# A change to a kernel

A Trainium2 kernel in raw Bass. Each change is traced through the code before it is run; then its result is given, and at the end why.

## The inputs

From the reference program:

~~~python
kernel_name = 'mk_decoder_preln_d1_seqx_r8_14d6cb'
~~~

The reference program's inputs, by name, type and shape:

~~~text
x: float32 [8, 128, 256]
ctx_2048: float32 [8, 128, 256]
L0_attn_W_dq: float32 [256, 128]
L0_attn_W_uq: float32 [128, 224]
L0_attn_W_qr: float32 [128, 32]
L0_attn_W_dkv: float32 [256, 170]
L0_attn_W_ukv: float32 [170, 480]
L0_attn_W_kr: float32 [256, 32]
L0_attn_W_o: float32 [256, 256]
L0_attn_q_ln_w: float32 [128]
L0_attn_q_ln_b: float32 [128]
L0_attn_kv_ln_w: float32 [170]
L0_attn_kv_ln_b: float32 [170]
L0_xattn_Wh: float32 [2, 128, 128]
L0_xattn_wg_w: float32 [256, 256]
L0_xattn_wo_w: float32 [256, 256]
L0_xattn_gn_gamma: float32 [256]
L0_xattn_gn_beta: float32 [256]
L0_ffn_gate_w: float32 [16, 256]
L0_ffn_w_gate_up: float32 [16, 256, 352]
L0_ffn_w_down: float32 [16, 176, 256]
L0_ffn_shared_gate_up: float32 [256, 704]
L0_ffn_shared_down: float32 [352, 256]
~~~

## The kernel

This version passes the check below. Parts that the changes do not touch are left out, as marked.

~~~python
import numpy as np
import concourse.bass as bass
from concourse import mybir
from contextlib import ExitStack
T = 128
B = 8
D = 256
KD = D // 128
H, DH = 16, 16
HN = 14
NOPE = HN * DH
ROPE = (H - HN) * DH
# ... lines 13 to 17 left out
CH = 4
NC = H // CH
# ... lines 20 to 22 left out
I = 176
# ... lines 24 to 30 left out
RB = 4
PAIRS = B // 2
EARLY = 6
C_ID, C_ROPE, C_HEAD, C_DECAY = 0, 128, 128 + 4 * DH, 128 + 4 * DH + 8
C_IOTA = C_DECAY + XH * T
C_N = C_IOTA + E
R_THR, R_LOW, R_BLK, R_SLOT, R_TOK, R_DUMMY = (int(v) for v in np.cumsum([0, B, E * E, BLOCKS, T, 2 * B]))
R_N = R_DUMMY + BLOCKS
def constants():
    c = np.zeros((128, C_N), np.float32)
    p = np.arange(128)
    c[:, C_ID:C_ID + 128] = np.eye(128)
    freqs = (1.0 / 10000.0 ** (np.arange(0, DH, 2, dtype=np.float32) / DH)).astype(np.float32)
# ... lines 44 to 50 stand in the diff
        decay = decay / np.sqrt(decay.sum(-1))[None, :] / np.sqrt(float(HD))
        c[:, C_DECAY + h * T:C_DECAY + (h + 1) * T] = decay.T
    c[:, C_IOTA:C_IOTA + E] = np.arange(E)
    return c
def routing_constants():
    c = np.zeros((128, R_N), np.float32)
    p = np.arange(128)[:, None]
    c[:, R_THR:R_THR + B] = 128.0 * np.arange(B)
    c[:, R_LOW:R_LOW + E * E] = (np.arange(E)[None, :] < np.arange(E)[:, None]).reshape(1, -1)
    c[:, R_BLK:R_BLK + BLOCKS] = np.arange(BLOCKS)
    c[:, R_SLOT:R_SLOT + T] = np.arange(T)
    c[:, R_TOK:R_TOK + B] = T * np.arange(B)
    c[:, R_TOK + B:R_TOK + 2 * B] = p + 1
    c[:, R_DUMMY:R_DUMMY + BLOCKS] = DUMMY + T * np.arange(BLOCKS) + p + 1
    return c
def bf16_constants():
    p = np.arange(128)
    c = np.concatenate([np.where(p[None, :] <= p[:, None], 0.0, MASKED), p[:, None] < p[None, :]], 1)
    return c.astype(mybir.dt.np(mybir.dt.bfloat16))
def decoder_layer(nc, x, ctx_in, table, table_b, table_r, w_m, w_q, w_kv, w_out, ln_q, ln_kv, wh, wg, wo, gn,
                  gate, w_gu, w_dn, s_gu_d, s_dn_d, out):
    f32, bf16, i32 = mybir.dt.float32, mybir.dt.bfloat16, mybir.dt.int32
    ALU, ACT, AX = mybir.AluOpType, mybir.ActivationFunctionType, mybir.AxisListType
    ctx = ExitStack()
    with ctx:
        def sb(name, shape, dt=f32):
            return ctx.enter_context(nc.sbuf_tensor(name, shape, dt))
# ... lines 78 to 81 left out
        tab = sb("tab", [128, C_N])
        wm_s = sb("wm_s", [128, KD, MW])
        idf = tab[:, C_ID:C_ID + 128]
        tabr = wm_s[:].rearrange("p k n -> p (k n)")[:, 0:R_N]
        tabb = sb("tabb", [128, 2 * 128], bf16)
        maskb, trib = (tabb[:, i * 128:(i + 1) * 128] for i in range(2))
# ... lines 88 to 91 left out
        wout_s = sb("wout_s", [128, KD, D])
        lnq_s = sb("lnq_s", [128, 2])
        lnkv_s = sb("lnkv_s", [KPH, 2, 2])
        wh_s = sb("wh_s", [128, XH, HD])
        wg_s = sb("wg_s", [128, KD, D])
        wo_s = sb("wo_s", [128, KD, D])
        gn_s = sb("gn_s", [128, KD, 2])
        gate_s = sb("gate_s", [128, KD, E])
        gu_s = sb("gu_s", [128, KD, E, 2 * I])
        dn_s = sb("dn_s", [IH, 2, E, D])
        sgu_s = sb("sgu_s", [128, KD, 2 * SI])
        x_s = sb("x_s", [128, B, D])
        x1_s = sb("x1_s", [128, B, D])
# ... lines 105 to 111 stand in the diff
        cqT = sb("cqT", [128, 2, T])
        ckvT = sb("ckvT", [KPH, 2, 2, T])
        qk = sb("qk", [128, 2, 2 * D])
# ... lines 115 to 122 stand in the diff
        o_s = sb("o_s", [128, 2, D])
        oT = sb("oT", [128, 2, KD, T])
        xb = sb("xb", [128, 2, D])
        bxT = sb("bxT", [128, 2, KD, T])
        cs = qx_s[:].rearrange("p b k t -> p (b k t)")[:, 0:B * D].rearrange("p (b d) -> p b d", b=B)
        cT = pr_s[:].rearrange("p r h t -> p (r h t)").rearrange("p (h j t) -> p h j t", h=XH, j=4)
        st = sb("st", [128, 2, 6])
        ag = sb("ag", [128, 2, 2, 2])
        ve = sb("ve", [128, 2, 2, 1])
        rs = sb("rs", [128, 2, 2, 1])
        agp = sb("agp", [128, 2, 2, 2, 2])
        vep = sb("vep", [128, 2, 2, 2])
        rsp = sb("rsp", [128, 2, 2, 2])
# ... lines 136 to 140 left out
        bank = [ctx.enter_context(nc.psum_tensor(f"bank{i}", [128, 512], f32)) for i in range(8)]
# ... lines 142 to 151 left out
        (pe_x_T, pe_latents, pe_latents_T, pe_keys_values, pe_queries, pe_qk_T, pe_scores, pe_probs_T,
         pe_weighed, pe_attn_T, pe_attn_out, pe_x1_T, pe_cross_queries, pe_cross_scores) = [sem(n) for n in (
            "pe_x_T pe_latents pe_latents_T pe_keys_values pe_queries pe_qk_T pe_scores pe_probs_T pe_weighed "
            "pe_attn_T pe_attn_out pe_x1_T pe_cross_queries pe_cross_scores").split()]
        pe_gates, act_gates = sem("pe_gates"), sem("act_gates")
        pe_ctx_T, pe_ctx_keys, pe_ctx_values = sem("pe_ctx_T"), sem("pe_ctx_keys"), sem("pe_ctx_values")
        chain = sem("chain")
        (dve_x_var, dve_x_normed, dve_queries, dve_masked, dve_row_max, dve_x1, dve_x1_var,
         dve_x1_normed, dve_latents_var, dve_latents_normed, dve_attn_normed) = [sem(n) for n in (
            "dve_x_var dve_x_normed dve_queries dve_masked dve_row_max dve_x1 dve_x1_var dve_x1_normed "
            "dve_latents_var dve_latents_normed dve_attn_normed").split()]
        (act_exp, act_keys_values, act_attn_T, act_x_T, act_qk_T, act_probs_T, act_x1_T,
         act_cross_queries, act_latents, act_ctx_T, act_ctx_keys, act_ctx_values) = [sem(n) for n in (
            "act_exp act_keys_values act_attn_T act_x_T act_qk_T act_probs_T act_x1_T act_cross_queries "
            "act_latents act_ctx_T act_ctx_keys act_ctx_values").split()]
        (pool_x_rstd, pool_latents_rstd, pool_x1_rstd, pool_keys_spread) = [sem(n) for n in (
            "pool_x_rstd pool_latents_rstd pool_x1_rstd pool_keys_spread").split()]
# ... lines 169 to 181 left out
        dma_gathered = [sem(f"dma_gathered{i}") for i in range(RB)]
        dma_scattered = [sem(f"dma_scattered{i}") for i in range(RB)]
# ... lines 184 to 189 left out
        def carve(t, cols):
            flat, at = t
            t[1] = at + cols
            return flat[:, at:at + cols]
        scr = [sc_s[:].rearrange("p r h t -> p (r h t)"), 0]
        prr = [pr_s[:].rearrange("p r h t -> p (r h t)"), 0]
        ptr = [prT[:].rearrange("p r h t -> p (r h t)"), 0]
        qtr = [qkT[:].rearrange("p r h t -> p (r h t)"), 0]
        qkr = [qk[:].rearrange("p r t -> p (r t)"), 0]
        aT = carve(scr, XH * T).rearrange("p (h t) -> p h t", h=XH)
        atmp = carve(scr, XH * T).rearrange("p (h t) -> p h t", h=XH)
# ... lines 201 to 207 left out
        lg = carve(qtr, B * E).rearrange("p (t e) -> p t e", t=B)
        ex = carve(qtr, B * E).rearrange("p (t e) -> p t e", t=B)
        prob = carve(qtr, B * E).rearrange("p (t e) -> p t e", t=B)
        s8 = sb("s8", [128, 8, B])
        oh = carve(qtr, 2 * B * E).rearrange("p (k t e) -> p k t e", k=2, t=B)
        t128 = carve(qtr, 2 * B * E).rearrange("p (k t e) -> p k t e", k=2, t=B)
        ohp = carve(qkr, 2 * B * E).rearrange("p (k t e) -> p k t e", k=2, t=B)
        mb = sb("mb", [128, B, E], bf16)
        cmp = carve(qkr, E * E).rearrange("p (a b) -> p a b", a=E)
        nb = sb("nb", [128, 3, E])
        posi = sb("posi", [128, 3, 2 * B], i32)
        posf = sb("posf", [128, 3, 2 * B])
        bcmp = carve(qkr, BLOCKS * E)[0:1, :].rearrange("p (a b) -> p a b", a=BLOCKS)
        be = sb("be", [1, 2, BLOCKS])
        bei = sb("bei", [1, BLOCKS], i32)
        shared_bank = [(6, 7), (3, 1)]
# ... lines 224 to 232 stand in the diff
        num_b = carve(qxr, 2 * B * BLOCKS).bitcast(bf16).rearrange("p (f n b) -> p f n b", f=2, n=2 * B)
        bx = carve(qxr, RB * D).rearrange("p (r n) -> p r n", r=RB)
        yg = [half.rearrange("p (r k d) -> p r k d", r=B // 2, k=2) for half in
              (cv_s[:].rearrange("p b h e -> p (b h e)"), gu_s[:].rearrange("p k e n -> p (k e n)")[:, 0:B * D])]
        yg = [yg[t // (B // 2)][:, t % (B // 2)] for t in range(B)]
        bs = carve(prr, 2 * I).rearrange("p (r n) -> p r n", r=2)
        bh = carve(prr, 2 * I).rearrange("p (r n) -> p r n", r=2)
        bhT = carve(ptr, 4 * T)[0:IH, :].rearrange("p (r k t) -> p r k t", r=2, k=2)
        idx = ptr[0][:, ptr[1]:].bitcast(i32)[:, 0:2 * BLOCKS].rearrange("p (k b) -> p k b", k=2)
        ids = ptr[0][:, ptr[1] + 64:ptr[1] + 64 + 4 * BLOCKS].rearrange("p (k b) -> p k b", k=4)
        def xpart(b):
            return [i for i, (lo, hi) in enumerate(XPARTS) if lo <= b < hi][0]
        block = ctx.enter_context(nc.Block())
        @block.sync
        def _(sp):
            xv = x.rearrange("b p d -> p b d")
            cv = ctx_in.rearrange("b p d -> p b d")
            sp.dma_start(x_s[:, 0:1, :], xv[:, 0:1, :]).then_inc(ld_x[0], 16)
            sp.dma_start(tab[:, C_ID:C_ID + 128], table[:, C_ID:C_ID + 128]).then_inc(ld_identity, 16)
            sp.dma_start(wm_s[:], w_m.rearrange("(k p) n -> p k n", p=128)).then_inc(ld_w_m, 16)
            sp.dma_start(cs[:, 0:4, :], cv[:, 0:4, :]).then_inc(ld_ctx0, 16)
            sp.dma_start(wh_s[:], wh.rearrange("h p n -> p h n")).then_inc(ld_wh, 16)
            sp.dma_start(tab[:, C_ROPE:], table[:, C_ROPE:]).then_inc(ld_table, 16)
            sp.dma_start(x_s[:, 1:3, :], xv[:, 1:3, :]).then_inc(ld_x[1], 16)
            sp.dma_start(wq_s[:], w_q).then_inc(ld_w_q, 16)
            sp.dma_start(tabb[:], table_b).then_inc(ld_table_b, 16)
            sp.dma_start(wkv_s[:], w_kv.rearrange("(k p) n -> p k n", p=KPH)).then_inc(ld_w_kv, 16)
            sp.dma_start(lnq_s[:], ln_q).then_inc(ld_ln, 16)
            sp.dma_start(lnkv_s[:], ln_kv.rearrange("(k p) n -> p k n", p=KPH)).then_inc(ld_ln, 16)
            sp.dma_start(x_s[:, 3:8, :], xv[:, 3:8, :]).then_inc(ld_x[2], 16)
            sp.dma_start(cs[:, 4:8, :], cv[:, 4:8, :]).then_inc(ld_ctx1, 16)
            sp.dma_start(wout_s[:], w_out.rearrange("(k p) n -> p k n", p=128)).then_inc(ld_w_out, 16)
            sp.dma_start(wg_s[:], wg.rearrange("(k p) n -> p k n", p=128)).then_inc(ld_wg_wo, 16)
            sp.dma_start(wo_s[:], wo.rearrange("(k p) n -> p k n", p=128)).then_inc(ld_wg_wo, 16)
            sp.dma_start(gn_s[:], gn.rearrange("(k p) n -> p k n", p=128)).then_inc(ld_wg_wo, 16)
            sp.dma_start(gate_s[:], gate.rearrange("(k p) n -> p k n", p=128)).then_inc(ld_gate, 16)
            sp.dma_start(sgu_s[:], s_gu_d.rearrange("(k p) n -> p k n", p=128)).then_inc(ld_shared, 16)
            for k in range(KD):
                for e in range(0, E, 4):
                    sp.dma_start(gu_s[:, k, e:e + 4, :],
                                 w_gu[e:e + 4, k * 128:(k + 1) * 128, :].rearrange("e p n -> p e n")).then_inc(ld_gate_up, 16)
            for k in range(2):
                for e in range(0, E, 8):
                    sp.dma_start(dn_s[:, k, e:e + 8, :],
# ... lines 277 to 283 stand in the diff
                sp.wait_ge(dve_ffn_in, q + 1)
                sp.dma_start(ffn_in[2 * q * T:2 * (q + 1) * T, :].rearrange("(b p) d -> p b d", b=2),
                             x1_s[:, 2 * q:2 * q + 2, :]).then_inc(dma_ffn_in, 16)
            for r in range(RB):
                sp.wait_ge(dma_scattered[r], 16 * len(range(r, BLOCKS, RB)))
            for t in range(B):
                sp.dma_start(yg[t],
                             expert_out[0:SLOTS, :].rearrange("(k b p) d -> b p k d", k=2, b=B)[t]).then_inc(dma_token_outputs[t], 16)
            sp.wait_ge(dma_out, 16 * B)
        @block.gpsimd
        def _(pool):
            nc.gpsimd.memset(halfpow[:], -0.5).then_inc(set_pool, 1)
            nc.gpsimd.memset(v_s[:, :, :, DH:DH + 1], 1.0).then_inc(set_pool, 1)
            pool.wait_ge(set_pool, 2)
            def rsqrt(kind, b, ready, done):
                pool.wait_ge(ready, b + 1)
                nc.gpsimd.tensor_tensor(rs[:, kind, b % 2, :], ve[:, kind, b % 2, :], halfpow[:, 0:1],
                                        ALU.pow).then_inc(done, 1)
            def rsqrt_latent(b):
                pool.wait_ge(dve_latents_var, b + 1)
                nc.gpsimd.tensor_tensor(rs2[:, b % 2, :], ve2[:, b % 2, :], halfpow[:], ALU.pow).then_inc(pool_latents_rstd, 1)
            def expand(b, g):
                pool.wait_ge(act_qk_T, b + 1)
                if b >= 2:
# ... lines 308 to 315 stand in the diff
            for i in range(-2, B + 2):
                if tiles(i - 2):
                    rsqrt(LX1, i - 2, dve_x1_var, pool_x1_rstd)
                if tiles(i + 2):
                    rsqrt_latent(i + 2)
                if tiles(i + 1):
                    expand(i + 1, 0)
                if 0 < i + 3 < B:
                    rsqrt(LX, i + 3, dve_x_var, pool_x_rstd)
                if tiles(i + 1):
                    expand(i + 1, 1)
            def rsqrt_pair(kind, q, ready, done):
                pool.wait_ge(ready, q + 1)
                nc.gpsimd.tensor_tensor(rsp[:, kind, q % 2, :], vep[:, kind, q % 2, :], halfpow[:], ALU.pow).then_inc(done, 1)
            def gate_mix(q):
# ... lines 331 to 334 left out
                nc.gpsimd.tensor_tensor(zT[q % 2][:], qx_s[:, 2 * q:2 * q + 2, 0:KD, :].rearrange("p b k t -> p k b t"),
                                        yT[q % 2][:], ALU.mult).then_inc(pool_gated, 1)
# ... lines 337 to 349 left out
            for f in range(2):
                last = nc.gpsimd.tensor_tensor(
                    num_b[:, f].rearrange("p (k t) b -> p k t b", k=2), num.rearrange("p (k t) b -> p k t b", k=2),
                    tabr[:, R_TOK + f * B:R_TOK + (f + 1) * B].unsqueeze(1).unsqueeze(3).to_broadcast([128, 2, B, BLOCKS]),
                    ALU.mult)
            last.then_inc(pool_block_numbers, 1)
            LAG = RB + 3
            pool.wait_ge(dma_ffn_in, 16 * PAIRS)
            pool.wait_ge(dve_rows, 1)
            for i in range(BLOCKS + LAG):
                if i < BLOCKS:
                    if i >= RB:
                        pool.wait_ge(pe_block_T, i - RB + 1)
                    pool.indirect_dma_start(bx[:, i % RB, :], None, ffn_in[:],
                                            bass.IndirectOffsetOnAxis(ap=idx[:, 0, i:i + 1], axis=0)).then_inc(dma_gathered[i % RB], 16)
                k = i - LAG
                if k >= 0:
                    pool.wait_ge(dve_expert_out, k + 1)
                    pool.indirect_dma_start(expert_out[:], bass.IndirectOffsetOnAxis(ap=idx[:, 1, k:k + 1], axis=0),
                                            by[:, k % RB, :], None).then_inc(dma_scattered[k % RB], 16)
        @block.tensor
        def _(pe):
            mm, tr = nc.tensor.matmul, nc.tensor.transpose
# ... lines 373 to 379 left out
            def front_project(b):
# ... lines 381 to 383 left out
                for k in range(KD):
                    last = mm(bank[4][:, 0:MW], xT[:, b % 2, k, :], wm_s[:, k, :], start=k == 0, stop=k == KD - 1)
# ... lines 386 to 393 left out
            def keys_values(b):
                pe.wait_ge(act_latents, b + 1)
                if b >= 3:
                    pe.wait_ge(act_attn_T, b - 2)
                for k in range(2):
                    last = mm(bank[3][:, 0:NOPE + D], ckvT[:, b % 2, k, :], wkv_s[:, k, :], start=k == 0, stop=k == 1)
                last.then_inc(pe_keys_values, 1)
                mm(bank[4][:, 0:QW], cqT[:, b % 2, :], wq_s[:], start=True, stop=True).then_inc(pe_queries, 1)
            def qk_transpose(b):
                pe.wait_ge(dve_queries, b + 1)
                pe.wait_ge(act_keys_values, b + 1)
                pe.wait_ge(act_x_T, min(b + 2, B))
# ... lines 406 to 423 stand in the diff
                    pe.wait_ge(act_probs_T, n)
                for h in range(CH):
                    last = tr(bank[2][:, h * T:(h + 1) * T], pr_s[:, n % 2, h, :], idf)
                last.then_inc(pe_probs_T, 1)
            def weigh_values(n):
                b, c = n // NC, n % NC
                pe.wait_ge(act_probs_T, n + 1)
                if c == 0 and b >= 1:
                    pe.wait_ge(dve_attn_normed, b)
                for h in range(CH):
                    hh = c * CH + h
                    last = mm(bank[6][:, hh * (DH + 1):(hh + 1) * (DH + 1)], prT[:, n % 2, h, :],
                              v_s[:, b % 3, hh, :], start=True, stop=True)
                last.then_inc(pe_weighed, 1)
            def out_bank(b):
                return bank[3] if b < B - 1 else bank[0]
            def out_transpose(b):
# ... lines 441 to 443 left out
                if b == B - 1:
                    pe.wait_ge(dve_masked, NC * B)
# ... lines 446 to 448 left out
            def out_project(b):
                pe.wait_ge(act_attn_T, b + 1)
                pe.wait_ge(act_keys_values, min(b + 4, B))
                for k in range(KD):
                    last = mm(out_bank(b)[:, 0:D], oT[:, b % 2, k, :], wout_s[:, k, :], start=k == 0, stop=k == KD - 1)
# ... lines 454 to 459 left out
            def cross_queries(b):
                pe.wait_ge(act_x1_T, b + 1)
                pe.wait_ge(act_qk_T, min(b + 4, B))
                if b == B - 1:
                    pe.wait_ge(dve_masked, NC * B)
                for h in range(XH):
                    last = mm(bank[5 if b < B - 1 else 1][:, h * T:(h + 1) * T], wh_s[:, h, :], qx_s[:, b, XH + h, :],
                              start=True, stop=True)
                last.then_inc(pe_cross_queries, 1)
            def cross_scores(b):
                pe.wait_ge(act_cross_queries, b + 1)
                for h in range(XH):
                    last = mm(bank[7][:, h * T:(h + 1) * T], ck_s[:, h, b, :], qx_s[:, b, h, :],
                              start=b == 0 and h == 0, stop=b == B - 1, skip_group_check=True)
                last.then_inc(pe_cross_scores, 1)
            def ctx_part(g, step):
# ... lines 476 to 481 left out
                if step == 1:
                    pe.wait_ge(ld_wh, 16)
                    for h in range(XH):
                        pe.wait_ge(act_ctx_T, XH * g + h + 1)
                        if g:
                            pe.wait_ge(act_ctx_values, 2)
                        mm(bank[h][:], wh_s[:, h, :], cT[:, h, :, :], start=True, stop=True).then_inc(pe_ctx_keys, 1)
                if step == 2:
                    pe.wait_ge(act_ctx_keys, XH * (g + 1))
                    for j in range(4):
                        for h in range(XH):
                            last = mm(bank[1 + j // 2][:, (j % 2) * D + h * HD:(j % 2) * D + (h + 1) * HD],
# ... lines 494 to 496 left out
            def gates(q, m):
                if q < 2 and m == 0:
                    pe.wait_ge(act_gates, 1) if q else pe.wait_ge(dve_queries, B)
                if q == 3 and m == 0:
                    pe.wait_ge(act_cross_queries, B - 1)
                for k in range(KD):
                    last = mm(bank[gate_bank[q]][:, 2 * m * T:2 * (m + 1) * T], wg_s[:, k, m * 128:(m + 1) * 128],
                              qx_s[:, 2 * q:2 * q + 2, XH + k, :], start=k == 0, stop=k == KD - 1)
                if m == KD - 1:
                    last.then_inc(pe_gates, 1)
            def cross_residual(q):
                if q == 0:
                    pe.wait_ge(act_x1_T, B - 1)
                if q >= 2:
                    pe.wait_ge(act_x2, q - 1)
                mm(bank[cross_bank[q % 2]][:], idf, x1_s[:, 2 * q:2 * q + 2, :].rearrange("p b d -> p (b d)"),
# ... lines 513 to 520 stand in the diff
                    weigh_values(n - 3)
            pe.wait_ge(ld_identity, 16)
            front_transpose(0)
            pe.wait_ge(ld_w_m, 16)
            front_project(0)
            ctx_part(0, 0)
            ctx_part(0, 1)
            latent_transpose(0)
            ctx_part(0, 2)
            pe.wait_ge(ld_w_q, 16)
            pe.wait_ge(ld_w_kv, 16)
            front_transpose(1)
            keys_values(0)
            ctx_part(1, 0)
            front_project(1)
            qk_transpose(0)
            ctx_part(1, 1)
            latent_transpose(1)
            ctx_part(1, 2)
            pe.wait_ge(ld_table_b, 16)
            pe.wait_ge(act_ctx_keys, 4)
            for i in range(B):
# ... lines 543 to 548 stand in the diff
                if tiles(i + 2):
                    front_transpose(i + 2)
                if i == 0:
                    pe.wait_ge(act_ctx_values, 4)
                attention(NC * i + 1)
                if tiles(i - 2):
# ... lines 555 to 560 stand in the diff
                if tiles(i - 2):
                    cross_transpose(i - 2)
                if tiles(i - 3):
                    cross_scores(i - 3)
                if i == B - 2:
                    gates(0, 0)
                attention(NC * i + 3)
                if i == B - 2:
                    gates(0, 1)
                if i == B - 1:
                    gates(1, 0)
                if tiles(i - 1):
                    out_transpose(i - 1)
# ... lines 574 to 578 left out
            attention(NC * B)
            attention(NC * B + 1)
            attention(NC * B + 2)
# ... lines 582 to 595 left out
            def cross_mix(q):
                pe.wait_ge(dve_decayed, 1)
                o = bank[mix_bank[q]][:].rearrange("p (b h e) -> p b h e", b=2, h=XH)
                for h in range(XH):
                    last = mm(o[:, :, h, :], aT[:, h, :], cv_s[:, 2 * q:2 * q + 2, h, :],
# ... lines 601 to 610 left out
            def cross_out(q):
                pe.wait_ge(pool_gated, q + 1)
                for b in range(2):
                    for k in range(KD):
                        last = mm(bank[cross_bank[q % 2]][:, b * D:(b + 1) * D], zT[q % 2][:, k, b, :], wo_s[:, k, :],
# ... lines 616 to 626 left out
            def router(q):
                pe.wait_ge(act_ffn_in_T, q + 1)
                for b in (2 * q, 2 * q + 1):
                    for k in range(KD):
                        last = mm(bank[5][:, b * E:(b + 1) * E], xfT[:, k, b, :], gate_s[:, k, :],
                                  start=k == 0, stop=k == KD - 1)
                last.then_inc(pe_logits, 1)
            def shared_gate(b):
                pe.wait_ge(act_ffn_in_T, b // 2 + 1)
                pe.wait_ge(dve_shared_hidden, b - 1) if b >= 2 else pe.wait_ge(act_x2, (b + 1) * PAIRS // 2)
                for k in range(KD):
                    last = mm(bank[shared_bank[b % 2][0]][:, 0:SI], xfT[:, k, b, :], sgu_s[:, k, 0:SI],
                              start=k == 0, stop=k == KD - 1)
                last.then_inc(pe_shared_gate, 1)
            def shared_up(b):
                for k in range(KD):
                    last = mm(bank[shared_bank[b % 2][1]][:, 0:SI], xfT[:, k, b, :], sgu_s[:, k, SI:2 * SI],
# ... lines 644 to 652 left out
            def shared_down(b):
# ... lines 654 to 656 left out
                for k in range(3):
                    r = min(128, SI - k * 128)
                    last = mm(bank[0][:, 0:D], shT[0:r, b % 2, k, :], sdn_s[0:r, k, :], start=k == 0, stop=k == 2)
                last.then_inc(pe_shared_down, 1)
            def count_pairs():
# ... lines 662 to 664 left out
                for t in range(B - 1):
                    mm(rank[:, (t + 1) * E:].rearrange("p (t e) -> p t e", e=E), onesb[:],
                       mb[:, t:t + 1, :].to_broadcast([128, B - 1 - t, E]), start=t == 0, stop=False,
                       skip_group_check=True)
                mm(rank, trib, mb[:].rearrange("p t e -> p (t e)"), start=False, stop=True, skip_group_check=True)
                for t in range(B):
                    last = mm(bank[2][:, B * E:(B + 1) * E], onesb[:], mb[:, t, :], start=t == 0, stop=t == B - 1)
                last.then_inc(pe_counts, 1)
            def slot_table():
                pe.wait_ge(dve_slot_hot, 1)
                pe.wait_ge(pool_block_numbers, 1)
                for k in range(2):
                    for t in range(B):
                        for f in range(2):
                            last = mm(bank[5][:, k * BLOCKS:(k + 1) * BLOCKS], hot[:, k * B + t, :],
# ... lines 680 to 695 left out
            def expert_up(i, par, e):
# ... lines 697 to 699 left out
                for k in range(KD):
                    last = mm(bank[2 + par][:, 0:2 * I], bxT[:, par, k, :], gu_s[:, k, bass.ds(e, 1), :],
                              start=k == 0, stop=k == KD - 1)
                last.then_inc(pe_expert_up, 1)
            def expert_down(i, par, e):
                pe.wait_ge(act_hidden_T, i + 1)
                for k in range(2):
                    last = mm(bank[4 + par][:, 0:D], bhT[:, par, k, :], dn_s[:, k, bass.ds(e, 1), :],
                              start=k == 0, stop=k == 1)
                last.then_inc(pe_expert_down, 1)
            expert_reg = [pe.alloc_register(f"expert{j}") for j in range(RB)]
# ... lines 711 to 714 left out
            def step(i, j, nth):
                par = j % 2
                block_transpose((j + 3) % RB, nth + (j + 3) // RB, i + 1)
                expert_up(i, par, expert((j + 2) % RB))
                read_expert(i + 1, (j + 3) % RB)
                hidden_transpose(i - 1, 1 - par)
                expert_down(i - 2, par, expert(j % RB))
# ... lines 722 to 773 left out
            FULL = (BLOCKS - 3) // RB
            with pe.Fori(0, FULL) as nth:
                for j in range(RB):
                    step(nth * RB + (j + 2), j, nth)
            for i in range(RB * FULL + 2, BLOCKS - 1):
                step(i, i - 2 - RB * FULL, FULL)
            i = BLOCKS - 1
            expert_up(i, i % 2, expert(i % RB))
            hidden_transpose(i - 1, 1 - i % 2)
            expert_down(i - 2, i % 2, expert((i - 2) % RB))
            hidden_transpose(i, i % 2)
            expert_down(i - 1, 1 - i % 2, expert((i - 1) % RB))
            pe.wait_ge(dve_expert_out, i - 1)
            expert_down(i, i % 2, expert(i % RB))
# ... lines 788 to 790 left out
                if b + 1 < B:
                    shared_gate(b + 1)
                pe.wait_ge(dve_expert_out, BLOCKS)
                shared_transpose(b)
                if b + 1 < B:
                    shared_up(b + 1)
                shared_down(b)
        @block.scalar
        def _(act):
            copy = lambda o, i: nc.scalar.activation(o, i, ACT.Copy)
            def exps(n):
                act.wait_ge(dve_row_max, n + 1)
# ... lines 803 to 810 stand in the diff
                if b >= 2:
                    act.wait_ge(pe_qk_T, b - 1)
                if b >= 3:
                    act.wait_ge(pe_weighed, NC * (b - 2))
                copy(qk[:, b % 2, D:D + NOPE], bank[3][:, 0:NOPE])
                copy(v_s[:, b % 3, :, 0:DH], bank[3][:, NOPE:NOPE + D].rearrange("p (h d) -> p h d", h=H)).then_inc(act_keys_values, 1)
            def ot_out(b):
                act.wait_ge(pe_attn_T, b + 1)
                if b >= 2:
                    act.wait_ge(pe_attn_out, b - 1)
                copy(oT[:, b % 2, :, :].rearrange("p k t -> p (k t)"), bank[3 if b < B - 1 else 0][:, 0:D]).then_inc(act_attn_T, 1)
            def xT_out(b):
# ... lines 823 to 826 left out
            def qkT_out(b):
                act.wait_ge(pe_qk_T, b + 1)
                if b >= 2:
                    act.wait_ge(pe_scores, NC * (b - 1))
                    act.wait_ge(pool_keys_spread, 2 * (b - 1))
                copy(qkT[:, b % 2, :, :].rearrange("p k t -> p (k t)"), bank[5][:, 0:4 * T]).then_inc(act_qk_T, 1)
            def prT_out(n):
                act.wait_ge(pe_probs_T, n + 1)
                if n >= 2:
                    act.wait_ge(pe_weighed, n - 1)
# ... lines 837 to 850 left out
            def latents_out(b):
# ... lines 852 to 854 left out
                nc.scalar.activation(cqT[:, b % 2, :], bank[4][:, 0:T], ACT.Identity, scale=lnq_s[:, 0:1], bias=lnq_s[:, 1:2])
                for k in range(2):
                    last = nc.scalar.activation(ckvT[:, b % 2, k, :], bank[4][0:KPH, (k + 1) * T:(k + 2) * T],
                                                ACT.Identity, scale=lnkv_s[:, k, 0:1], bias=lnkv_s[:, k, 1:2])
                last.then_inc(act_latents, 1)
            def ctx_out(g, step):
# ... lines 861 to 870 left out
                if step == 2:
                    for j in range(2):
                        act.wait_ge(pe_ctx_values, 2 * g + j + 1)
                        copy(cv_s[:, 4 * g + 2 * j:4 * g + 2 * j + 2, :, :].rearrange("p j h t -> p (j h t)"),
                             bank[1 + j][:]).then_inc(act_ctx_values, 1)
            tiles = lambda b: 0 <= b < B
            def attention(n):
                if 0 <= n - 2 < NC * B:
                    prT_out(n - 2)
                if 0 <= n < NC * B:
# ... lines 881 to 894 left out
            for i in range(B):
                attention(NC * i)
# ... lines 897 to 900 left out
                attention(NC * i + 1)
                attention(NC * i + 2)
# ... lines 903 to 906 left out
                if i >= 0:
                    prT_out(NC * i + 1)
# ... lines 909 to 912 left out
                exps(NC * i + 3)
# ... lines 914 to 917 left out
            attention(NC * B)
            attention(NC * B + 1)
# ... lines 920 to 927 left out
            def yT_out(q):
# ... lines 929 to 931 left out
                for k in range(KD):
                    last = nc.scalar.activation(yT[q % 2][:, k, :, :].rearrange("p b t -> p (b t)"),
                                                bank[2][:, 2 * k * T:2 * (k + 1) * T],
                                                ACT.Identity, scale=gn_s[:, k, 0:1], bias=gn_s[:, k, 1:2])
# ... lines 936 to 947 left out
            def shT_out(b):
# ... lines 949 to 951 left out
                copy(shT[:, b % 2, 0:2, :].rearrange("p k t -> p (k t)"), bank[4][:, 0:2 * T])
                copy(shT[0:SI - 256, b % 2, 2, :], bank[4][0:SI - 256, 2 * T:3 * T]).then_inc(act_shared_T, 1)
# ... lines 954 to 967 left out
            nc.scalar.activation(ex, lg, ACT.Exp).then_inc(act_router_exp, 1)
# ... lines 969 to 1005 left out
        def _(dve):
# ... lines 1007 to 1011 left out
                dve.wait_ge(chain, count[0])
            def variance(kind, b, src, eps, done):
                link(V.bn_stats(st[:, 0, :], src))
                link(V.bn_aggr(ag[:, kind, b % 2, :], st[:, 0, :]))
                V.tensor_scalar_add(ve[:, kind, b % 2, :], ag[:, kind, b % 2, 1:2], eps).then_inc(done, 1)
            def normalize(kind, b, o, src):
                return V.tensor_scalar(o, src, ag[:, kind, b % 2, 0:1], rs[:, kind, b % 2, :], ALU.subtract, ALU.mult)
            def x_variance(b):
                dve.wait_ge(ld_x[xpart(b)], 16)
                variance(LX, b, x_s[:, b, :], LN_EPS, dve_x_var)
            def x_normalize(b):
                dve.wait_ge(pool_x_rstd, b + 1)
# ... lines 1024 to 1038 stand in the diff
                V.tensor_tensor(dst, t[:, 0:ROPE], t[:, ROPE:2 * ROPE], ALU.add).then_inc(done, 1)
            def q_out(b):
                dve.wait_ge(pe_queries, b + 1)
                if b >= 2:
                    dve.wait_ge(pe_qk_T, b - 1)
                link(V.tensor_copy(qk[:, b % 2, 0:NOPE], bank[4][:, 0:NOPE]))
                rope(b % 2, 0, bank[4][:, NOPE:NOPE + 2 * ROPE], qk[:, b % 2, NOPE:D], dve_queries)
            def latent_variance(b):
                dve.wait_ge(pe_latents, b + 1)
                V.bn_stats(st[:, 0, :], bank[4][:, 0:QP])
                link(V.bn_stats(st[:, 1, :], bank[4][:, QP:QP + KP]))
                V.bn_aggr(ag2[:, b % 2, 0, :], st[:, 0, :])
                link(V.bn_aggr(ag2[:, b % 2, 1, :], st[:, 1, :]))
                V.tensor_scalar_add(ve2[:, b % 2, :], ag2[:, b % 2, :, 1], LN_EPS).then_inc(dve_latents_var, 1)
            def latent_normalize(b):
# ... lines 1054 to 1057 left out
                for j, (lo, hi) in enumerate(((0, QP), (QP, QP + KP))):
                    V.tensor_scalar(lat[:, b % 2, lo:hi], bank[4][:, lo:hi], ag2[:, b % 2, j, 0:1],
                                    rs2[:, b % 2, j:j + 1], ALU.subtract, ALU.mult)
                rope(b % 2, 1, bank[4][:, QP + KP:MW], qk[:, b % 2, D + NOPE:2 * D], dve_latents_normed)
            def out_normalize(b):
                o = bank[6][:, 0:H * (DH + 1)].rearrange("p (h d) -> p h d", h=H)
                dve.wait_ge(pe_weighed, NC * (b + 1))
                link(V.reciprocal(rden[:, b % 2, :], o[:, :, DH]))
                if b >= 2:
                    dve.wait_ge(pe_attn_T, b - 1)
                V.tensor_tensor(o_s[:, b % 2, :].rearrange("p (h d) -> p h d", h=H), o[:, :, 0:DH],
                                rden[:, b % 2, :].unsqueeze(2).to_broadcast([128, H, DH]), ALU.mult).then_inc(dve_attn_normed, 1)
            def residual_attention(b):
                dve.wait_ge(pe_attn_out, b + 1)
                V.tensor_tensor(x1_s[:, b, :], bank[3 if b < B - 1 else 0][:, 0:D], x_s[:, b, :], ALU.add).then_inc(dve_x1, 1)
                dve.wait_ge(dve_x1, b + 1)
                variance(LX1, b, x1_s[:, b, :], LN_EPS, dve_x1_var)
            def x1_normalize(b):
                dve.wait_ge(pool_x1_rstd, b + 1)
                if b >= 2:
                    dve.wait_ge(pe_x1_T, b - 1)
                normalize(LX1, b, xb[:, b % 2, :], x1_s[:, b, :]).then_inc(dve_x1_normed, 1)
            V.memset(onesb[:], 1.0).then_inc(set_ones, 1)
            x_variance(0)
            x_normalize(0)
# ... lines 1083 to 1109 stand in the diff
            x1_normalize(B - 2)
            out_normalize(B - 1)
            residual_attention(B - 1)
            x1_normalize(B - 1)
            dve.wait_ge(pe_cross_scores, B)
            link(V.tensor_tensor(atmp, bank[7][:, 0:XH * T].rearrange("p (h t) -> p h t", h=XH),
                                 tab[:, C_DECAY:C_DECAY + XH * T].rearrange("p (h t) -> p h t", h=XH), ALU.mult))
            link(V.scalar_tensor_tensor(aT, atmp, -1.0, atmp, ALU.mult, ALU.max))
            V.tensor_scalar_max(aT, aT, 1.0).then_inc(dve_decayed, 1)
            def variance_pair(kind, q, src, eps, done):
                V.bn_stats(st[:, 0, :], src[:, 0, :])
                link(V.bn_stats(st[:, 1, :], src[:, 1, :]))
                V.bn_aggr(agp[:, kind, q % 2, 0, :], st[:, 0, :])
                link(V.bn_aggr(agp[:, kind, q % 2, 1, :], st[:, 1, :]))
                V.tensor_scalar_add(vep[:, kind, q % 2, :], agp[:, kind, q % 2, :, 1], eps).then_inc(done, 1)
            def normalize_pair(kind, q, o, src):
                for b in range(2):
                    last = V.tensor_scalar(o[:, b, :], src[:, b, :], agp[:, kind, q % 2, b, 0:1],
                                           rsp[:, kind, q % 2, b:b + 1], ALU.subtract, ALU.mult)
# ... lines 1129 to 1148 left out
            def shared_mul(b):
# ... lines 1150 to 1153 left out
                V.tensor_tensor(sh[:, b % 2, :], bank[shared_bank[b % 2][1]][:, 0:SI], sg[:, b % 2, :],
                                ALU.mult).then_inc(dve_shared_hidden, 1)
# ... lines 1156 to 1174 left out
            iota = tab[:, C_IOTA:C_IOTA + E].unsqueeze(1).to_broadcast([128, B, E])
            wide = lambda s: s.unsqueeze(2).to_broadcast([128, B, E])
# ... lines 1177 to 1180 left out
            link(V.reduce_max(s8[:, 4, :], logits, AX.X))
            V.tensor_tensor(lg, logits, wide(s8[:, 4, :]), ALU.subtract).then_inc(dve_logits, 1)
            dve.wait_ge(act_router_exp, 1)
            link(V.reduce_sum(s8[:, 5, :], ex, AX.X))
            link(V.reciprocal(s8[:, 6, :], s8[:, 5, :]))
            link(V.tensor_tensor(prob, ex, wide(s8[:, 6, :]), ALU.mult))
            def best(k):
                link(V.reduce_max(top_w[k], prob, AX.X))
                link(V.tensor_tensor(t128[:, 0], prob, wide(top_w[k]), ALU.is_lt))
                link(V.scalar_tensor_tensor(t128[:, 1], t128[:, 0], float(E), iota, ALU.mult, ALU.add))
                link(V.tensor_reduce(top_i[k], t128[:, 1], op=ALU.min, axis=AX.X))
# ... lines 1192 to 1194 left out
            link(V.scalar_tensor_tensor(prob, oh[:, 0], -2.0, prob, ALU.mult, ALU.add))
# ... lines 1196 to 1202 left out
            link(V.tensor_tensor(c, bank[2][:, B * E:(B + 1) * E].unsqueeze(2).to_broadcast([128, E, B]),
                                 tabr[:, R_THR:R_THR + B].unsqueeze(1).to_broadcast([128, E, B]), ALU.is_gt))
            link(V.reduce_sum(nb[:, 0, :], c, AX.X))
            link(V.tensor_tensor(cmp, nb[:, 0, :].unsqueeze(1).to_broadcast([128, E, E]),
                                 tabr[:, R_LOW:R_LOW + E * E].rearrange("p (a b) -> p a b", a=E), ALU.mult))
            link(V.reduce_sum(nb[:, 1, :], cmp, AX.X))
            link(V.tensor_scalar_mul(nb[:, 2, :], nb[:, 1, :], float(T)))
            shared_add(1)
            link(V.tensor_tensor(t128[:, 0], bank[2][:, 0:B * E].rearrange("p (t e) -> p t e", e=E),
                                 nb[:, 2, :].unsqueeze(1).to_broadcast([128, B, E]), ALU.add))
            link(V.tensor_tensor(ohp, t128[:, 0:1].to_broadcast([128, 2, B, E]), oh, ALU.mult))
            link(V.reduce_sum(posf[:, 0, :], ohp.rearrange("p k t e -> p (k t) e"), AX.X))
# ... lines 1215 to 1220 left out
            V.tensor_tensor(num, tabr[:, R_BLK:R_BLK + BLOCKS].unsqueeze(1).to_broadcast([128, 2 * B, BLOCKS]),
                                 posf[:, 2, :].unsqueeze(2).to_broadcast([128, 2 * B, BLOCKS]), ALU.is_equal).then_inc(dve_block_hot, 1)
            V.tensor_tensor(hot, tabr[:, R_SLOT:R_SLOT + T].unsqueeze(1).to_broadcast([128, 2 * B, T]),
                            posf[:, 1, :].unsqueeze(2).to_broadcast([128, 2 * B, T]), ALU.is_equal).then_inc(dve_slot_hot, 1)
            shared_mul(4)
            shared_add(3)
            link(V.tensor_tensor(bcmp, nb[0:1, 1, :].unsqueeze(1).to_broadcast([1, BLOCKS, E]),
                                 tabr[0:1, R_BLK:R_BLK + BLOCKS].unsqueeze(2).to_broadcast([1, BLOCKS, E]), ALU.is_le))
            link(V.reduce_sum(be[:, 0, :], bcmp, AX.X))
# ... lines 1230 to 1234 left out
            link(V.tensor_scalar(ids[:, 2, :], ids[:, 0, :], 0.0, float(B * T), ALU.is_gt, ALU.mult))
            V.tensor_scalar(idx[:, 0, :], ids[:, 1, :], -1.0, 0.0, ALU.add, ALU.max)
            link(V.scalar_tensor_tensor(ids[:, 3, :], ids[:, 1, :], 0.0, tabr[:, R_DUMMY:R_DUMMY + BLOCKS],
                                        ALU.is_equal, ALU.mult))
# ... lines 1239 to 1248 left out
            def h_mul(i, par, first=False):
# ... lines 1250 to 1252 left out
                V.tensor_tensor(bh[:, par, :], bank[2 + par][:, I:2 * I], bs[:, par, :], ALU.mult).then_inc(dve_hidden, 1)
            def y_out(i, par, slot, nth):
                dve.wait_ge(pe_expert_down, i + 1)
                if not (isinstance(i, int) and i < RB):
                    dve.wait_ge(dma_scattered[slot], 16 * nth)
                V.tensor_copy(by[:, slot, :], bank[4 + par][:, 0:D]).then_inc(dve_expert_out, 1)
# ... lines 1259 to 1263 left out
            for i in range(2, RB + 2):
# ... lines 1265 to 1267 left out
            FULL = (BLOCKS - 3 - RB) // RB
            with dve.Fori(0, FULL) as n:
                for j in range(RB):
                    i = n * RB + (j + RB + 2)
# ... lines 1272 to 1274 left out
            for i in range(RB * (FULL + 1) + 2, BLOCKS + 2):
# ... lines 1276 to 1279 left out
                y_out(i - 2, i % 2, (i - 2) % RB, (i - 2) // RB)
            shared_mul(EARLY)
            shared_mul(EARLY + 1)
            for t in range(0, B, 2):
# ... lines 1284 to 1288 left out
                for k in range(2):
                    for u in (t, t + 1):
                        dve.wait_ge(dve_first_sum, u + 1) if k else dve.wait_ge(dma_token_outputs[u], 16)
                        V.scalar_tensor_tensor(x_s[:, u, :], yg[u][:, k, :], top_w[k][:, u:u + 1], x_s[:, u, :],
                                               ALU.mult, ALU.add).then_inc(dve_second_sum if k else dve_first_sum, 1)
def kernel(**inputs):
# ... lines 1295 to 1299 left out
    def swapped(w):
        return w.reshape(w.shape[0], -1, 2, DH // 2)[:, :, ::-1, :].reshape(w.shape)
# ... lines 1302 to 1334 left out
~~~

## The check

Each version is built for the chip and then run in the instruction-level simulator with its race detector on. The run must end, and the outputs must be finite and agree with the reference within bounds. A version can fail by a data race, a semaphore race, a deadlock, NaN or inf, wrong values, a read of memory that it has not written, or a refusal by the build. The simulator fills memory that was never written with NaN and refuses most reads of bytes that still belong to an earlier tile.

## Change 1, to the kernel above

~~~diff
--- before.py
+++ after.py
@@ -44,7 +44,7 @@
     ang = p.astype(np.float32)[:, None] * freqs[None, :]
     cos, sin = np.cos(ang), np.sin(ang)
     c[:, C_ROPE:C_ROPE + 4 * DH] = np.concatenate([cos, cos, cos, cos, -sin, sin, -sin, sin], 1)
-    c[:, C_HEAD:C_HEAD + 8] = p[:, None] // DH == np.arange(8)[None, :]
+    c[:, C_HEAD:C_HEAD + CH] = (p[:, None] // DH) % CH == np.arange(CH)[None, :]
     for h in range(XH):
         expo = (p[None, :] - p[:, None]).astype(np.float64)
         decay = np.where(expo <= 0, (1.0 - 2.0 ** (-5.0 - h)) ** expo, 0.0)
@@ -105,7 +105,7 @@
         qx_s = sb("qx_s", [128, B, 4, T])
         ck_s = sb("ck_s", [128, XH, B, T])
         cv_s = sb("cv_s", [128, B, XH, HD])
-        kbd = sb("kbd", [128, 2, 2, 8, T])
+        kbd = sb("kbd", [128, 2, 2, CH, T])
         xh = sb("xh", [128, 2, D])
         xT = sb("xT", [128, 2, KD, T])
         lat = sb("lat", [128, 2, QP + KP])
@@ -115,8 +115,8 @@
         rope_t = sb("rope_t", [128, 2, 2, 2 * ROPE])
         v_s = sb("v_s", [128, 3, H, DH + 1])
         qkT = sb("qkT", [128, 2, 4, T])
-        mx = sb("mx", [128, 2, CH])
-        sc_s = sb("sc_s", [128, 2, CH, T])
+        mx = sb("mx", [128, 4, CH])
+        sc_s = sb("sc_s", [128, 4, CH, T])
         pr_s = sb("pr_s", [128, 2, CH, T])
         prT = sb("prT", [128, 2, CH, T])
         rden = sb("rden", [128, 2, H])
@@ -224,9 +224,9 @@
         spare = [kbd[:].rearrange("p a g h t -> p (a g h t)"), 0]
         sg = carve(spare, 2 * SI).rearrange("p (r n) -> p r n", r=2)
         sh = carve(spare, 2 * SI).rearrange("p (r n) -> p r n", r=2)
-        shT = carve(spare, 6 * T).rearrange("p (r k t) -> p r k t", r=2, k=3)
-        sdn_s = carve(spare, 3 * D).rearrange("p (k n) -> p k n", k=3)
-        by = carve(spare, RB * D).rearrange("p (r n) -> p r n", r=RB)
+        shT = sb("shT", [128, 2, 3, T])
+        sdn_s = v_s[:].rearrange("p r h d -> p (r h d)")[:, 0:3 * D].rearrange("p (k n) -> p k n", k=3)
+        by = scr[0][:, 2 * CH * T:2 * CH * T + RB * D].rearrange("p (r n) -> p r n", r=RB)
         qxr = [qx_s[:].rearrange("p b k t -> p (b k t)"), 0]
         hot = carve(qxr, B * T).bitcast(bf16).rearrange("p (n t) -> p n t", n=2 * B)
         num = carve(qxr, 2 * B * BLOCKS).rearrange("p (n b) -> p n b", n=2 * B)
@@ -277,7 +277,7 @@
                                  w_dn[e:e + 8, k * IH:(k + 1) * IH, :].rearrange("e p n -> p e n")).then_inc(ld_down, 16)
             sp.wait_ge(pe_latents, B)
             sp.dma_start(tabr, table_r).then_inc(ld_table_r, 16)
-            sp.wait_ge(pe_scores, NC * B)
+            sp.wait_ge(pe_weighed, NC * B)
             sp.dma_start(sdn_s[:, 0:2, :], s_dn_d[0:256, :].rearrange("(k p) n -> p k n", p=128)).then_inc(ld_shared, 16)
             sp.dma_start(sdn_s[0:SI - 256, 2, :], s_dn_d[256:SI, :]).then_inc(ld_shared, 16)
             for q in range(PAIRS):
@@ -308,8 +308,8 @@
                     pool.wait_ge(pe_scores, NC * (b - 2) + 2 * (g + 1))
                 nc.gpsimd.tensor_tensor(
                     kbd[:, b % 2, g, :, :],
-                    qkT[:, b % 2, 2 + g, :].unsqueeze(1).to_broadcast([128, 8, T]),
-                    tab[:, C_HEAD:C_HEAD + 8].unsqueeze(2).to_broadcast([128, 8, T]), ALU.mult).then_inc(pool_keys_spread, 1)
+                    qkT[:, b % 2, 2 + g, :].unsqueeze(1).to_broadcast([128, CH, T]),
+                    tab[:, C_HEAD:C_HEAD + CH].unsqueeze(2).to_broadcast([128, CH, T]), ALU.mult).then_inc(pool_keys_spread, 1)
             rsqrt(LX, 0, dve_x_var, pool_x_rstd)
             pool.wait_ge(ld_table, 16)
             tiles = lambda b: 0 <= b < B
@@ -406,18 +406,17 @@
                 for k in range(4):
                     last = tr(bank[5][:, k * T:(k + 1) * T], qk[:, b % 2, k * 128:(k + 1) * 128], idf)
                 last.then_inc(pe_qk_T, 1)
-            def scores(n):
-                b, c = n // NC, n % NC
-                g = c // 2
-                if c == 0:
+            def score_pair(m):
+                b, g = m // 2, m % 2
+                if g == 0:
                     pe.wait_ge(act_qk_T, b + 1)
-                if c % 2 == 0:
-                    pe.wait_ge(pool_keys_spread, 2 * b + g + 1)
-                if n >= 2:
-                    pe.wait_ge(dve_masked, n - 1)
-                h0 = (c % 2) * CH
-                o = bank[n % 2][:].rearrange("p (h k) -> p h k", h=CH)
-                mm(o, qkT[:, b % 2, g, :], kbd[:, b % 2, g, h0:h0 + CH, :], start=True, stop=True).then_inc(pe_scores, 1)
+                pe.wait_ge(pool_keys_spread, m + 1)
+                if m >= 1:
+                    pe.wait_ge(dve_masked, 2 * m)
+                for half in range(2):
+                    rows = slice(64 * half, 64 * half + 64)
+                    o = bank[half][:].rearrange("p (h k) -> p h k", h=CH)
+                    mm(o, qkT[rows, b % 2, g, :], kbd[rows, b % 2, g, :, :], start=True, stop=True).then_inc(pe_scores, 1)
             def prob_transpose(n):
                 pe.wait_ge(act_exp, n + 1)
                 if n >= 1:
@@ -513,8 +512,6 @@
                    start=True, stop=False, skip_group_check=True)
             tiles = lambda b: 0 <= b < B
             def attention(n):
-                if 0 <= n < NC * B:
-                    scores(n)
                 if 0 <= n - 2 < NC * B:
                     prob_transpose(n - 2)
                 if 0 <= n - 3 < NC * B:
@@ -543,6 +540,7 @@
                 if i == 2:
                     pe.wait_ge(ld_w_out, 16)
                     pe.wait_ge(ld_wg_wo, 48)
+                score_pair(2 * i)
                 attention(NC * i)
                 if tiles(i + 1):
                     keys_values(i + 1)
@@ -555,6 +553,7 @@
                     out_project(i - 2)
                 if tiles(i + 2):
                     front_project(i + 2)
+                score_pair(2 * i + 1)
                 attention(NC * i + 2)
                 if tiles(i + 1):
                     qk_transpose(i + 1)
@@ -803,8 +802,8 @@
                 if n >= 2:
                     act.wait_ge(pe_probs_T, n - 1)
                 for h in range(CH):
-                    last = nc.scalar.activation(pr_s[:, n % 2, h, :], sc_s[:, n % 2, h, :], ACT.Exp,
-                                                bias=mx[:, n % 2, h:h + 1])
+                    last = nc.scalar.activation(pr_s[:, n % 2, h, :], sc_s[:, n % 4, h, :], ACT.Exp,
+                                                bias=mx[:, n % 4, h:h + 1])
                 last.then_inc(act_exp, 1)
             def kv_out(b):
                 act.wait_ge(pe_keys_values, b + 1)
@@ -1024,15 +1023,16 @@
                 if b >= 2:
                     dve.wait_ge(pe_x_T, b - 1)
                 normalize(LX, b, xh[:, b % 2, :], x_s[:, b, :]).then_inc(dve_x_normed, 1)
-            def mask_max(n):
+            def mask(n):
                 s = bank[n % 2][:].rearrange("p (h k) -> p h k", h=CH)
                 dve.wait_ge(pe_scores, n + 1)
-                if n >= 2:
-                    dve.wait_ge(act_exp, n - 1)
-                V.scalar_tensor_tensor(sc_s[:, n % 2, :, :], s, DH ** -0.5, maskb.unsqueeze(1).to_broadcast([128, CH, T]),
+                if n >= 4:
+                    dve.wait_ge(act_exp, n - 3)
+                V.scalar_tensor_tensor(sc_s[:, n % 4, :, :], s, DH ** -0.5, maskb.unsqueeze(1).to_broadcast([128, CH, T]),
                                        ALU.mult, ALU.add).then_inc(dve_masked, 1)
+            def row_max(n):
                 dve.wait_ge(dve_masked, n + 1)
-                V.tensor_reduce(mx[:, n % 2, :], sc_s[:, n % 2, :, :], op=ALU.max, axis=AX.X, negate=True).then_inc(dve_row_max, 1)
+                V.tensor_reduce(mx[:, n % 4, :], sc_s[:, n % 4, :, :], op=ALU.max, axis=AX.X, negate=True).then_inc(dve_row_max, 1)
             def rope(par, which, src, dst, done):
                 t = rope_t[:, par, which, :]
                 link(V.tensor_tensor(t, src, tab[:, C_ROPE:C_ROPE + 2 * ROPE], ALU.mult))
@@ -1083,27 +1083,28 @@
             dve.wait_ge(ld_table, 16)
             dve.wait_ge(ld_table_b, 16)
             tiles = lambda b: 0 <= b < B
-            def chunk(n):
-                if 0 <= n < NC * B:
-                    mask_max(n)
+            def pair(m):
+                if m >= 0:
+                    mask(2 * m)
+                    mask(2 * m + 1)
+                    row_max(2 * m)
+                    row_max(2 * m + 1)
             for i in range(-2, B):
-                chunk(NC * i)
+                pair(2 * i)
                 if 0 < i + 2 < B:
                     x_normalize(i + 2)
                 if tiles(i + 1):
                     q_out(i + 1)
-                chunk(NC * i + 1)
                 if tiles(i - 2):
                     residual_attention(i - 2)
                     x1_normalize(i - 2)
-                chunk(NC * i + 2)
+                pair(2 * i + 1)
                 if tiles(i + 2):
                     latent_variance(i + 2)
                 if tiles(i - 1):
                     out_normalize(i - 1)
                 if tiles(i + 2):
                     latent_normalize(i + 2)
-                chunk(NC * i + 3)
                 if 0 < i + 3 < B:
                     x_variance(i + 3)
             residual_attention(B - 2)
~~~

### Trace

1. The hunks in order.
- Constants: `C_HEAD` now fills CH=4 columns with `(p // DH) % CH`; columns 4 to 7 stay zero.
- `kbd` shrinks from `[128,2,2,8,T]` to `[128,2,2,4,T]`.
- `mx` and `sc_s` grow from 2 to 4 slots.
- `shT` becomes its own tensor, `sdn_s` moves onto `v_s`, and `by` moves to columns 1024.. of `sc_s`. `sg` and `sh` stay on `kbd`.
- Sync: the `sdn_s` load waits on `pe_weighed` 32 instead of `pe_scores` 32.
- Pool: `expand` makes 4 blocks.
- PE: `scores(n)` becomes `score_pair(m)`, two matmuls with K=64 into banks 0 and 1. It leaves `attention` and is called before `attention(4i)` and `attention(4i+2)`.
- ACT: `exps` reads slots n%4.
- DVE: `mask_max` splits into `mask` and `row_max`; `chunk` becomes `pair(2i)` and `pair(2i+1)`.

2. Head mask. Does a pair give the right scores? Group g holds 8 heads of 16 rows. Rows 0-63 have (p//16)%4 = 0..3, which are heads 8g..8g+3. Rows 64-127 give heads 8g+4..8g+7. Half 0 contracts rows 0-63 of `qkT` with `kbd` rows 0-63, so block h keeps only head 8g+h. Chunk n = 2m+half equals 4b+2g+half, the old c. All columns of `kbd` that are read are written by `expand`. The values hold.

3. Operand legality. Both operands start at partition 0 or at 64, K=64, output 512 fp32 in one bank. The Trainium skill (TensorE: Matmul & The Clock Gate) allows row groups at 0/32/64/96. Its PSUM page forbids two row tiles in one bank at the same time. Here half 0 always goes to bank 0 and half 1 always to bank 1, so the two concurrent tiles use different banks.

4. Space. `kbd` loses 2*2*4*128*4 = 8192 bytes per partition. `sc_s` gains 4096, `mx` 32, `shT` 3072. The net falls by about 1 KB. `v_s` has 3*16*17 = 816 columns, above the 768 of `sdn_s`. `by` ends at 1024+1024 = 2048, exactly the size of `sc_s`. The earlier carves fitted in the old 1024 columns. `kbd` has 2048 columns; `sg` and `sh` take 4*SI, and with SI at most 384 that is at most 1536.

5. Reuse of `v_s`. The last readers are `weigh_values`, ending with `pe_weighed` 32. `wait_ge(pe_weighed, NC * B)` covers them, and they themselves waited for the ACT copies that wrote `v_s`. `by` is written by DVE after the router work, long past exps(31). It closes.

6. `sc_s` ring. mask(n) waits `act_exp` n-3, and exps(n-4) raises it to n-3, so slot n%4 is free. At n=4 the wait is 1, at n=31 it is 28. `mx` slot n%4 is rewritten by `row_max(n)`, issued after that wait on the same engine. `row_max(2m)` waits `dve_masked` 2m+1; all increments come from DVE, in order.

7. Bank ring. `score_pair(m)` waits `dve_masked` 2m: both masks of pair m-1. At m=1 the wait is 2, at m=15 it is 30. The uses in the last tile, `out_transpose(B-1)` and `cross_queries(B-1)`, wait `dve_masked` 32. These close for pair against pair.

8. Deadlock, middle trip i=3. PE: score_pair(6), attention(12), keys_values(4), front_transpose(5), attention(13), out_project(1), front_project(5), score_pair(7). DVE: pair(6), x_normalize(5), q_out(4), residual_attention(1), x1_normalize(1), pair(7). mask(15) waits `act_exp` 12, met by exps(11) in ACT's previous trip. score_pair(7) waits `dve_masked` 14 from pair(6). No cycle appears in the printed lines. At i=-2 and -1 the `pair` calls have m<0 and do nothing. In the last trip pair(15) waits `act_exp` 28, which is also from the trip before.

9. First trip, i=0: who used banks 0 and 1 before `score_pair(0)`? `ctx_part(1, 2)` writes `bank[1 + j // 2]`, so banks 1 and 2 hold the context values of the second half. ACT evacuates them with `copy(cv_s[...], bank[1 + j][:]).then_inc(act_ctx_values, 1)`; for g=1, j=0 that reads bank 1 after `pe_ctx_values` 3 and raises `act_ctx_values` to 3.

10. Which wait guards bank 1 against that copy? The code has `if i == 0: pe.wait_ge(act_ctx_values, 4)`, placed just before `attention(NC * i + 1)`. In the old code the first write of bank 1 was `scores(1)` inside `attention(1)`, after this wait; `scores(0)` used bank 0 only. After the change `score_pair(2 * i)` stands before `attention(NC * i)`, so its half=1 matmul writes bank 1 ahead of the wait.

11. Does another wait give the same order? `score_pair(0)` waits `act_qk_T` 1 and `pool_keys_spread` 1; m=0 skips the `dve_masked` wait. PE also waited `act_ctx_keys` 4, raised by ACT's key copies, which `ctx_part(1, 2)` needed before it even wrote the values. `ld_table_b` concerns a load. `pool_keys_spread` 1 follows from `act_qk_T` 1 and the table. So the only possible cover is `act_qk_T` 1, if ACT did `qkT_out(0)` after `ctx_out(1, 2)`.

12. Is it so? ACT's preamble is in left-out lines. On PE, `qk_transpose(0)` stands before `ctx_part(1, 1)` and `ctx_part(1, 2)`, so an ACT queue in matching order does `qkT_out(0)` first. The separate wait on `act_ctx_values` 4 also fits a program where `act_qk_T` does not cover it. Then `act_qk_T` 1 may arrive well before the value copy, and expand(0,0) runs while PE works on `ctx_part(1, 1)` and later steps. After the last value matmul PE goes straight to `score_pair(0)`, while ACT still has to copy bank 1 and bank 2.

13. Effect. The half=1 matmul writes bank 1 while ACT reads it for `cv_s` of tiles 4 and 5. The PSUM page calls TensorE write with ScalarE read on one bank and quadrant at the same time a collision, and the bytes can also be overwritten before the read. With the race detector on, this unordered pair is reported before any output comparison.

14. Remaining places. Bank 0 at m=0: the key copies out of banks 0 and 1 are covered by `act_ctx_keys` 4. Bank 2: `prob_transpose(0)` runs in attention(2), after the `act_ctx_values` 4 wait. `qkT` rewrite by `qkT_out(b)` waits `pe_scores` 4(b-1), still the full tile's count. Pool's `pe_scores` wait for `kbd` reuse, 4(b-2)+2(g+1), matches two increments per pair.

15. Weighing. Arithmetic, rings, space and counts close. The one open item is the bank 1 write of `score_pair(0)` before `wait_ge(act_ctx_values, 4)`, met in the first attention trip. It would be saved only by an unseen ACT order that the PE order speaks against. The forecast is a data race on PSUM bank 1.

Verdict before the run: it fails with a data race (chance of passing: 6 in 100).

### Result

The version failed with a data race.

~~~text
PsumBankConflict: PSUM bank conflict (core 0): Activation READ(bank1) and the earlier PE WRITE(bank1) both use PSUM bank 1, partitions 0-31, and nothing orders them: the earlier instruction is PE instruction #59 and engine Activation is only synchronized with PE instructions through #53.
Prior Instruction I-578 :  PE Matmult out=[dt.float32@bank1_set:[[512, 128], [1, 512]]] in=[dt.float32@kbd_set+131072:[[2048, 64], [1, 512]], dt.float32@qkT_set+65536:[[1024, 64], [1, 128]]] start_tensor_calc=True stop_tensor_calc=True tile_size=(64, 128) tile_position=(64, 0)  update:S[pe_scores]++1
Current Instruction I-2008 : ACT Activation wait:S[pe_ctx_values]>=3 out=[dt.float32@cv_s_set+1024:[[2048, 128], [1, 512]]] in=[dt.float32@bank1_set:[[512, 128], [1, 512]], 0, 1, 0] func=ActivationFunctionType.Copy  update:S[act_ctx_values]++1
~~~

## Trying a fix

Step 10 found it: PE instruction #59 is the half=1 matmul of `score_pair(0)`; the message's Activation read of `bank1`, waiting for `pe_ctx_values` 3, is the copy into `cv_s`. The wait for `act_ctx_values` 4 must precede `score_pair(0)`; placing it before the loop does that.

~~~diff
--- before.py
+++ after.py
@@ -537,4 +537,5 @@
             pe.wait_ge(ld_table_b, 16)
             pe.wait_ge(act_ctx_keys, 4)
+            pe.wait_ge(act_ctx_values, 4)
             for i in range(B):
                 if i == 2:
@@ -547,6 +548,4 @@
                 if tiles(i + 2):
                     front_transpose(i + 2)
-                if i == 0:
-                    pe.wait_ge(act_ctx_values, 4)
                 attention(NC * i + 1)
                 if tiles(i - 2):
~~~

Both copies now finish before banks 0 and 1 receive scores. The new risk is a deadlock if ACT ran `exps(0)` before those copies. The message speaks against it: `exps(0)` follows `row_max(0)`, hence `mask(1)` and PE #59, yet Activation is synchronized only through #53. Later bank uses wait for `dve_masked`, and the `sc_s`, `kbd` and `v_s` reuses close. A fault hidden in left-out lines remains possible. Chance of passing: 88 in 100.

The patched version passed the check.

The run confirms that the patch cures the fault without a deadlock; the patched version was not run on a chip. The whole change stays. Bank 1 itself needs only `act_ctx_values` 3; count 4 also covers bank 2, whose first new writer in the printed lines is `prob_transpose(0)`. What is given up is that `keys_values(1)`, `front_transpose(2)` and the half=0 matmul of `score_pair(0)` may run beside the last context copies; only the half=1 matmul needed the wait moved ahead of it. The printed lines show no other place to mend.

## Why change 1 failed

Two engines on one PSUM bank and quadrant need an order. The rule comes from the message and from the PSUM page of the Trainium skill. Before the change, `scores(0)` touched bank 0 alone, and the wait before `attention(NC * i + 1)` still preceded `scores(1)`. By that page the hardware does not arbitrate, and a collision can give wrong data. A matmul that lands before the copy also replaces the context values, so a chip could give wrong values, depending on timing.

The trace in hindsight. The forecast of a data race on bank 1 was right. Steps 9, 10 and 13 decided it, and they hold.

Step 12 guessed the left-out ACT order from the PE order. The message settles the doubt, since nothing orders the pair. The picture of `expand(0, 0)` running beside `ctx_part(1, 1)` stays a guess. Step 11 is incomplete where it derives `pool_keys_spread` 1 from `act_qk_T` 1 and the table: in Pool's queue `rsqrt_latent(1)`, which waits for `dve_latents_var` 2, stands before `expand(0, 0)`. The message shows that this path does not order the pair either.

The recounts hold: 992 bytes saved, `dve_masked` 2m up to 30, `act_exp` n-3 up to 28. The patched version's pass supports the closings on rings, space and head mask in the simulator; for a chip, the row-tile closing in step 3 rests on the skill pages.

To carry over. When a change issues a PSUM write earlier or widens it to another bank, list every bank it now touches, on the first trip too, and check that every earlier access by another engine to that bank and quadrant is still ordered before the moved write.
